# A change to a kernel

A Trainium2 kernel in raw Bass. Each change is traced through the code before it is run; then its result is given, and at the end why.

## The inputs

From the reference program:

~~~python
kernel_name = 'mk_adaln_d1_jaxref_r8_f70f1d'
~~~

The reference program's inputs, by name, type and shape:

~~~text
L0_attn_q: float32 [16, 256, 128]
L0_attn_Wq: float32 [128, 128]
L0_attn_bq: float32 [128]
L0_attn_Wk: float32 [128, 128]
L0_attn_bk: float32 [128]
L0_attn_Wv: float32 [128, 128]
L0_attn_bv: float32 [128]
L0_attn_Wo: float32 [128, 128]
L0_attn_bo: float32 [128]
L0_attn_rel_table: float32 [129, 8]
L0_ffn_rw1: float32 [128, 512]
L0_ffn_rb1: float32 [512]
L0_ffn_rw2: float32 [512, 8]
L0_ffn_rb2: float32 [8]
L0_ffn_w1: float32 [8, 128, 512]
L0_ffn_b1: float32 [8, 512]
L0_ffn_w2: float32 [8, 512, 128]
L0_ffn_b2: float32 [8, 128]
L0_c: float32 [16, 128]
L0_wmod: float32 [128, 768]
~~~

## The kernel

This version passes the check below. Parts that the changes do not touch are left out, as marked.

~~~python
import concourse.bass as bass
from concourse import mybir
from contextlib import ExitStack
B, S, E = 16, 256, 128
H, D = 16, 8
REL = 64
HID, EXP = 512, 8
EPS = 1e-5
TT = B * S // 128
JB = S // 128
FP = mybir.dt.float32
FR = mybir.dt.float32r
U32 = mybir.dt.uint32
ALU = mybir.AluOpType
ACT = mybir.ActivationFunctionType
AX = mybir.AxisListType
def rep(ap, axis, n):
    shape = list(ap.shape)
    shape.insert(axis, n)
    return ap.unsqueeze(axis).broadcast_to(shape)
HG = H // 4
PAIRS = H // 2
STEPS = B * PAIRS
AHEAD = 6
SLOTS = 8
STAGES = 4
RINGS = 4
RW = 3 * REL
PITCH = 320
BASES = (2 * REL - 1, 0)
COLS = (0, S - RW)
FIRST = slice(0, 4)
REST = slice(4, TT)
LAST = 4
LATE = B - 2
START = 7
M_SLOTS = ((("q23", 1),), (("logits", -3), ("v", 1)), (("k01", 1),), (("k23", 1),),
           (("y", -1), ("nh", 2)), (("u01", -2),), (("u23", -2),), (("q01", 2),))
X_SLOTS = ((), (), (("rows", -3),), (("turn", -2),), (("back", -2),), (), (("t", -1),), (("rank", -3),))
BY_ACT = ("y", "nh", "back")
M_OF, X_OF = {}, {}
M_DONE, X_DONE = {}, {}
# ... lines 43 to 58 left out
def so_far(done, b, p):
    n = PAIRS * b + p + 1
    at = n // PAIRS, n % PAIRS
    return done[at] if at in done else done["end"]
CT = 512
CHUNKS = B * S // CT
CK = CT // 128
EARLY = slice(0, 2 * CK)
LATER = slice(2 * CK, TT)
HK = HID // 128
TOKENS = B * S
ET = 384
EK = ET // 128
MOST = -(-TOKENS // ET)
AREA = TOKENS + ET
ROW = E + 1
JOBS = (2 * TOKENS + EXP * (ET - 1)) // ET
UNUSED = EXP * AREA
NO_ROW = 2 * TOKENS
def program(nc, q, Wq, bq, Wk, bk, Wv, bv, Wo, bo, rel, rw1, rb1, rw2, rb2, w1, b1, w2, b2, c,
            wmod, out):
    x_v = q.rearrange("b (n p) e -> p (b n) e", p=128)
    out_v = out.rearrange("b (n p) e -> p (b n) e", p=128)
    with ExitStack() as ctx:
        def sb(name, shape, dt=FP):
            return ctx.enter_context(nc.sbuf_tensor(name, shape, dt))
        X = sb("X", [128, TT, E])
        ident = sb("ident", [128, 128])
        modT = sb("modT", [128, 6, B])
        mv = sb("mv", [128, TT, 2])
        rstd = sb("rstd", [128, TT])
# ... lines 90 to 93 left out
        b1T = sb("b1T", [128, EXP, HK])
        b2T = sb("b2T", [128, EXP])
        rows = sb("rows", [128, 2, RINGS, 2, ROW])
        slot_u = sb("slot_u", [128, 2, TT], U32)
        earlier = sb("earlier", [128, TT + 1, EXP])
        ones = sb("ones", [128, 128])
        p2 = sb("p2", [128, TT])
        firstrow = sb("firstrow", [128, JOBS], U32)
        expert = sb("expert", [128, JOBS], U32)
        fill = sb("fill", [128, EK, ROW])
        slots_d = nc.dram_tensor("slots_d", (UNUSED + ET, ROW), FP, kind="Internal").ap()
        filled = ctx.enter_context(nc.semaphore("filled"))
        sent = [ctx.enter_context(nc.semaphore(f"sent{k}")) for k in range(RINGS)]
# ... lines 107 to 110 left out
                 (b1T[:], b1.rearrange("x (k p) -> p x k", p=128)),
                 (b2T[:], b2.rearrange("x p -> p x"))]
        pairs_d = nc.dram_tensor("pairs_d", (EXP, 2, 128, 2, HID), FP, kind="Internal").ap()
        attention(nc, x_v, X, ident, modT, mv, rstd, Wq, bq, Wk, bk, Wv, bv, Wo, bo, rel, c, wmod,
                  ahead, rw1_s, rb1T, rw2_s, rb2T, w1, w2, pairs_d, rows, slot_u, earlier, ones,
                  slots_d, sent, p2, firstrow, expert, fill, filled)
        mixture(nc, X, ident, modT, pairs_d, b1T, b2T, out_v, slots_d, sent, p2, firstrow, expert, filled)
def past(engine, semaphore, count):
    if not isinstance(count, int) or count > 0:
        engine.wait_ge(semaphore, count)
def shifted(b, p, n):
    return b + (p + n) // PAIRS, (p + n) % PAIRS
def before(b, p):
    return shifted(b, p, -1)
def shifted_hg(b, g):
    return b + g // HG, g % HG
def attention(nc, x_v, X, ident, modT, mv, rstd, Wq, bq, Wk, bk, Wv, bv, Wo, bo, rel, c, wmod,
              ahead, rw1_s, rb1T, rw2_s, rb2T, w1, w2, pairs_d, rows, slot_u, earlier, ones,
              slots_d, sent, p2, firstrow, expert, fill, filled):
    ctx = ExitStack()
    with ctx:
        def t(name, shape, dt=FP):
            return ctx.enter_context(nc.sbuf_tensor(name, shape, dt))
        dist_d = nc.dram_tensor("dist_d", (SLOTS, 2, 2, 128, PITCH), FP, kind="Internal").ap()
        dist_rows = dist_d.rearrange("s h q i c -> s i (h q) c")
        dist_flat = dist_d.rearrange("s h q i c -> s q h (i c)")
        Wqk_in = t("Wqk_in", [128, 2, E])
        Wqk = t("Wqk", [128, 2, H, 4, D])
        b_in = t("b_in", [1, 2, E])
        b_row = t("b_row", [1, 2, H, 4, D])
# ... lines 141 to 162 left out
        tmp = t("tmp", [128, TT])
        nrm = t("nrm", [128, 2, E])
        hT = t("hT", [128, S])
        xqk = t("xqk", [128, 4, 2, S])
        part = t("part", [128, 2, S], FR)
        Qst = t("Qst", [128, 2, HG, S], FR)
        Kst = t("Kst", [128, 2, HG, S], FR)
        V = t("V", [128, 2, JB, HG, 4, HG, D])
        stage = t("stage", [128, STAGES, 2, 2, RW])
        bias = t("bias", [128, SLOTS, 2, 2, S])
        NS = t("NS", [128, 2, 2, 2, S])
        nmax = t("nmax", [128, 2, 4])
        P = t("P", [128, 2, 2, 2, S])
        lsum = t("lsum", [128, 2, 2, 4, HG])
        linv = t("linv", [128, 2, 4, HG])
        linvD = t("linvD", [128, 2, 4, HG, D])
        PT = t("PT", [128, 2, 4, 2 * S])
        lrow = t("lrow", [128, S])
        zeros = t("zeros", [128, PITCH - RW])
        ctxT = t("ctxT", [128, S])
# ... lines 183 to 203 left out
        both = t("both", [128, 4, EXP])
# ... lines 205 to 207 left out
        v12 = t("v12", [128, 2, TT])
# ... lines 209 to 223 left out
        first_f = t("first_f", [128, JOBS])
        def pt(name, shape):
            return ctx.enter_context(nc.psum_tensor(name, shape, FP))
        psS = pt("psS", [128, 2, 512])
        psD = pt("psDist", [128, 2, 512])
        psT = pt("psT", [128, 2, 512])
        psO = pt("psO", [128, 512])
        psM = pt("psM", [128, 512])
        spare = psD[:, :, 2 * RW:2 * RW + 128]
        def sm(name):
            return ctx.enter_context(nc.semaphore(name))
        c_in, x_first, x_rest, wmod_in, qk_in, b_rows_in, weights_in, rel_in, ahead_in, cleared, pads_zero = (
            sm("c_in"), sm("x_first"), sm("x_rest"), sm("wmod_in"), sm("qk_in"), sm("b_rows_in"),
            sm("weights_in"), sm("rel_in"), sm("ahead_in"), sm("cleared"),
# ... lines 238 to 264 left out
        W_DMAS = 1 + 4 + 4 + 1
        def pad(engine, experts):
            engine.wait_ge(table, 1)
            for x in experts:
                n = engine.value_load(cnt_u[0:1, x:x + 1], min_val=0, max_val=TOKENS)
                engine.dma_start(slots_d[bass.ds(n + AREA * x, ET), :].rearrange("(p k) e -> p k e", p=128),
                                 fill[:]).then_inc(filled, 16)
        block = ctx.enter_context(nc.Block())
        @block.sync
        def _(sp):
            sp.dma_start(relB[:], rel[128:129, :]).then_inc(rel_in, 16)
            sp.dma_start(c_s[:], c).then_inc(c_in, 16)
            sp.dma_start(X[:, FIRST, :], x_v[:, FIRST, :]).then_inc(x_first, 16)
            for k, v in enumerate((bq, bk)):
                sp.dma_start(b_in[:, k, :], v.rearrange("(a e) -> a e", a=1)).then_inc(b_rows_in, 16)
# ... lines 280 to 291 left out
            def write(b, n):
                sp.wait_ge(dist_out, PAIRS * b + n + 1)
                past(sp, bias_in[n], 32 * b)
                sp.dma_start(dist_rows[n, :, :, 0:RW],
                             stage[:, n % STAGES, :, :, :].rearrange("p h q c -> p (h q) c")).then_inc(written[n], 16)
            def read(b, n):
                sp.wait_ge(written[n], 16 * b + 16)
                past(sp, max_done, 4 * (PAIRS * b + n) - 4 * SLOTS + 4)
                for q in range(2):
                    at = BASES[q]
                    src = dist_flat[n, q][:, at:at + 128 * (PITCH - 1)].rearrange("h (i c) -> i h c", c=PITCH - 1)
                    sp.dma_start(bias[:, n, :, q, COLS[q]:COLS[q] + RW], src[:, :, 0:RW]).then_inc(bias_in[n], 16)
            def load_piece(n):
                past(sp, pair_done, n)
                x, k = n // 2, n % 2
                src = w2[x].rearrange("(k p) e -> p k e", p=128) if k else w1[x].rearrange("p (k e) -> p k e", k=HK)
                sp.dma_start(raw[:].rearrange("p (k e) -> p k e", k=HK), src).then_inc(raw_in, 16)
            def store_piece(n):
                sp.wait_ge(pair_done, n + 1)
                sp.dma_start(pairs_d[n // 2, n % 2], pair[:].bitcast(FP)).then_inc(pair_out, 16)
# ... lines 312 to 345 left out
            def then(i):
                i.then_inc(pool_link, 1)
                links["n"] += 1
                pool.wait_ge(pool_link, links["n"])
# ... lines 350 to 358 left out
            def normalise(b):
                at = slice(2 * b, 2 * b + 2)
                then(pool.tensor_tensor(nrm[:], X[:, at, :], mv[:, at, 0:1].broadcast_to([128, 2, E]), ALU.subtract))
                pool.tensor_tensor(nrm[:], nrm[:], rep(rstd[:, at], 2, E), ALU.mult).then_inc(nrm_done, 1)
            def split_piece(n):
                pool.wait_ge(raw_in, 16 * n + 16)
                past(pool, pair_out, 16 * n)
                pool.tensor_tensor(pair[:, 0, :], raw[:], one[:], ALU.mult).then_inc(pair_high, 1)
                pool.wait_ge(pair_high, n + 1)
                pool.tensor_tensor(pair[:, 1, :], raw[:], pair[:, 0, :].bitcast(FP), ALU.subtract)\
                    .then_inc(pair_done, 1)
# ... lines 370 to 396 left out
            def widen(b):
                pool.wait_ge(linv_done, b + 1)
                past(pool, ctx_full, b)
                pool.tensor_copy(linvD[:].rearrange("p q a g d -> p (q a g) d"),
                                 rep(linv[:].rearrange("p q a g -> p (q a g)"), 2, D)).then_inc(linv_wide, 1)
# ... lines 402 to 413 left out
            def mix(r, half):
                pool.wait_ge(squashed, 2 * r + half + 1)
                at = slice(2 * half, 2 * half + 2)
                pool.tensor_tensor(th[:, at, :], z[:, at, :], th[:, at, :], ALU.mult).then_inc(mix_done, 1)
            def fill_rows(r):
                pool.wait_ge(x_act, so_far(X_DONE, r + 2, 4)[2])
                pool.tensor_copy(rows[:, 1, r % RINGS, :, 0:E], rows[:, 0, r % RINGS, :, 0:E])
                pool.tensor_copy(rows[:, :, r % RINGS, :, E:ROW].rearrange("p j k a -> p j (k a)"),
                                 token[:, :, 2 * r:2 * r + 2]).then_inc(moved, 1)
            def send(r):
                pool.wait_ge(slotted, r // 2 + 1)
                pool.wait_ge(moved, r + 1)
                for j in range(2):
                    for k in range(2):
                        n = 2 * r + k
                        pool.indirect_dma_start(
                            out=slots_d,
                            out_offset=bass.IndirectOffsetOnAxis(ap=slot_u[:, j, n:n + 1], axis=0),
                            in_=rows[:, j, r % RINGS, k, :], in_offset=None).then_inc(sent[r % RINGS], 16)
# ... lines 433 to 507 left out
            def gather(b, p):
                s = PAIRS * b + p
                for h in range(2):
                    act.wait_ge(turned, 2 * s + h + 1)
                    if p % 2 == 0 and h == 0:
                        past(act, values_done, HG * b + p // 2 - 1)
                    act.activation(PT[:, (p // 2) % 2, 2 * (p % 2) + h, :], psT[:, h, :], ACT.Copy)\
                        .then_inc(pt_done, 1)
# ... lines 516 to 523 left out
            def squash(r, half):
                act.wait_ge(m_dve, so_far(M_DONE, r + 2, 5 + half)[1])
                at = slice(2 * half, 2 * half + 2)
                act.activation(th[:, at, :], z[:, at, :], ACT.Tanh, scale=0.5).then_inc(squashed, 1)
            def sums(b):
                act.wait_ge(ctx_full, b + 1)
                past(act, ctx_done, b)
                act.activation(lrow[:], psO[:, S:2 * S], ACT.Copy).then_inc(lrow_done, 1)
            def back(r):
                past(act, sent[r % RINGS], 64 * (r // RINGS))
                act.activation(rows[:, 0, r % RINGS, :, 0:E], spare, ACT.Copy).then_inc(x_act, 1)
# ... lines 535 to 655 left out
            def spare_taken(b, p):
                past(pe, x_dve, X_DONE[b, p][1])
                past(pe, x_act, X_DONE[b, p][2])
# ... lines 659 to 708 left out
            def spread_l(b):
                pe.wait_ge(linv_wide, b + 1)
                for q in range(2):
                    mm = pe.transpose(psO[:, S + 128 * q:S + 128 * q + 128],
                                      linvD[:, q, :, :, :].rearrange("p a g d -> p (a g d)"), ident[:])
                mm.then_inc(ctx_full, 1)
# ... lines 715 to 759 left out
        def _(dve):
            linked = {"n": 0}
            def then(i):
                i.then_inc(link, 1)
                linked["n"] += 1
                dve.wait_ge(link, linked["n"])
# ... lines 766 to 833 left out
            def first(name, n, b, bank):
                dve.wait_ge(job_full, n + 1)
                take(name, b, bank).then_inc(job_done, 1)
# ... lines 837 to 853 left out
            def put_out(n, bank):
                p = n % PAIRS
                dve.wait_ge(dist_done, n + 1)
                if n >= STAGES:
                    dve.wait_ge(written[(n - STAGES) % SLOTS], 16 * ((n - STAGES) // SLOTS) + 16)
                dve.tensor_copy(stage[:, p % STAGES, :, :, :],
                                bank[:, :, 0:2 * RW].rearrange("p h (q c) -> p h q c", q=2)).then_inc(dist_out, 1)
            def moments(first, last):
                for n in range(first, last):
                    i = dve.bn_stats(stats[:, n, :], X[:, n, :])
                return i
# ... lines 865 to 905 left out
            def inverses(b):
                dve.wait_ge(exp_done, 4 * PAIRS * (b + 1))
                past(dve, linv_wide, b)
                dve.reciprocal(linv[:], lsum[:, b % 2, :, :, :]).then_inc(linv_done, 1)
            def context(b):
                dve.wait_ge(lrow_done, b + 1)
                if b > 0:
                    dve.wait_ge(m_full, so_far(M_DONE, b, 4)[0])
                dve.tensor_tensor(ctxT[:], psO[:, 0:S], lrow[:], ALU.mult).then_inc(ctx_done, 1)
            def halve():
                dve.wait_ge(ahead_in, 16 * len(ahead))
                dve.tensor_scalar(rw2_s[:], rw2_s[:], 0.5, None, ALU.mult).then_inc(halved, 1)
                dve.wait_ge(consts_done, 1)
                dve.tensor_scalar(least[:], until[:], 0.0, 1.2e-38, ALU.is_le, ALU.mult)
                dve.memset(places[:, 0:1], 0.0)
                then(dve.memset(places[:, 1:2], 1.0))
            def mix(r, half):
                dve.wait_ge(squashed, 2 * r + half + 1)
                at = slice(2 * half, 2 * half + 2)
                dve.tensor_tensor(th[:, at, :], z[:, at, :], th[:, at, :], ALU.mult).then_inc(mix_late, 1)
# ... lines 926 to 946 left out
            def moments_again(r):
                dve.wait_ge(x_dve, so_far(X_DONE, r + 1, 6)[1])
                past(dve, norm2_done, r)
                for k in range(2):
                    i = dve.bn_stats(stats2[:, k, :], X[:, 2 * r + k, :])
                i.then_inc(measured, 1)
            def variance(r):
                dve.wait_ge(measured, 2 * r + 1)
                for k in range(2):
                    i = dve.bn_aggr(mv2[:, k, :], stats2[:, k, :])
                i.then_inc(measured, 1)
            def slots(m, n):
                if n == 0:
                    dve.wait_ge(x_dve, so_far(X_DONE, 2 * m + 4, 7)[1])
                    dve.tensor_reduce(slot_f[:], slot_c[:], AX.X, ALU.add).then_inc(slot_link, 1)
                else:
                    dve.wait_ge(slot_link, m + 1)
                    dve.tensor_copy(slot_u[:, :, 4 * m:4 * m + 4], slot_f[:]).then_inc(slotted, 1)
# ... lines 965 to 977 left out
                def link_up(n):
                    if chosen_m is not None and 3 <= p <= 5:
                        choose(chosen_m, 3 * (p - 3) + n)
                    elif slotted_m is not None and p == 0 and n < 2:
                        slots(slotted_m, n)
# ... lines 983 to 1039 left out
            dve.tensor_scalar(ex[:], ex[:], float(EXP - 1), None, ALU.min)
            then(dve.tensor_scalar(first_f[:], first_f[:], float(UNUSED), None, ALU.min))
            dve.tensor_copy(expert[:], ex[:])
            dve.tensor_copy(firstrow[:], first_f[:])
            then(dve.tensor_tensor(vals[:], chosen[:], rep(logit[:], 1, 2), ALU.mult))
            then(dve.tensor_reduce(v12[:], vals[:], AX.X, ALU.add))
            dve.tensor_tensor(p2[:], v12[:, 1, :], v12[:, 0, :], ALU.subtract)
def statistics(then, dve, X, mv, stats, tiles):
    for n in range(tiles.start, tiles.stop):
        i = dve.bn_stats(stats[:, n, :], X[:, n, :])
    then(i)
    for n in range(tiles.start, tiles.stop):
        i = dve.bn_aggr(mv[:, n, :], stats[:, n, :])
    then(i)
def inverse(then, dve, rstd, mv, tmp, tiles):
    then(dve.reciprocal(rstd[:, tiles], rstd[:, tiles]))
    newton(then, dve, rstd[:, tiles], mv[:, tiles, 1], tmp[:, tiles])
def newton(then, dve, r, v, tmp):
    then(dve.tensor_tensor(tmp, r, r, ALU.mult))
    then(dve.tensor_tensor(tmp, tmp, v, ALU.mult))
    then(dve.tensor_scalar(tmp, tmp, -0.5, 1.5, ALU.mult, ALU.add))
    then(dve.tensor_tensor(r, r, tmp, ALU.mult))
def mixture(nc, X, ident, modT, pairs_d, b1T, b2T, out_v, slots_d, sent, p2, firstrow, expert, filled):
    with ExitStack() as ctx:
        def t(name, shape, dt=FP):
            return ctx.enter_context(nc.sbuf_tensor(name, shape, dt))
        def sm(name):
            return ctx.enter_context(nc.semaphore(name))
        results_d = nc.dram_tensor("results_d", (2 * TOKENS, E), FP, kind="Internal").ap()
        p1 = t("p1", [128, TT])
        y = t("y", [128, 2, EK, E])
        row_u = t("row_u", [128, JOBS, EK], U32)
        y_sent = [sm("y_sent0"), sm("y_sent1")]
        experts(nc, ident, slots_d, results_d, pairs_d, b1T, b2T, firstrow, expert, y, row_u, sent,
                filled, y_sent)
        combine(nc, X, ident, modT, results_d, p1, p2, y_sent, out_v)
def experts(nc, ident, slots_d, results_d, pairs_d, b1T, b2T, firstrow, expert, y, row_u, sent,
            filled, y_sent):
    with ExitStack() as ctx:
        def t(name, shape, dt=FP):
            return ctx.enter_context(nc.sbuf_tensor(name, shape, dt))
        def pt(name, shape):
            return ctx.enter_context(nc.psum_tensor(name, shape, FP))
        def sm(name):
            return ctx.enter_context(nc.semaphore(name))
        x = t("x", [128, 2, EK, ROW])
        wUp = t("wUp", [128, 2, 2, HID], FR)
        wDown = t("wDown", [128, 2, 2, HID], FR)
        xH = t("xH", [128, 2, ET], FR)
        xL = t("xL", [128, 2, ET], FR)
        F = t("F", [128, HK, ET])
        FH = t("FH", [128, 2, HK, ET], FR)
        FL = t("FL", [128, 2, HK, ET], FR)
        yT = t("yT2", [128, 2, ET])
        psX = pt("psX", [128, 512])
        psH = pt("psH", [128, 2, 512])
        psD = pt("psD", [128, 2, 512])
        psY = pt("psY", [128, 2, 512])
        x_in = [sm("x_in0"), sm("x_in1")]
        up_in = [sm("up_in0"), sm("up_in1")]
        down_in = [sm("down_in0"), sm("down_in1")]
        x_turned, x_high, x_low, rows_known = sm("x_turned"), sm("x_high"), sm("x_low"), sm("rows_known")
        up, silu, high, low, down, y_biased, y_turned, y_rows = (
            sm("up"), sm("silu"), sm("high"), sm("low"), sm("down"), sm("y_biased"), sm("y_turned"),
            sm("y_rows"))
        block = ctx.enter_context(nc.Block())
        def of_tile(engine, j):
            return engine.value_load(expert[0:1, j:j + 1], min_val=0, max_val=EXP - 1)
        def arrivals(j):
            return 16 * (j // 2) + 16
        @block.sync
        def _(sp):
            def load_x(j):
                past(sp, x_turned, j - 1)
                past(sp, rows_known, j - 1)
                n = sp.value_load(firstrow[0:1, j:j + 1], min_val=0, max_val=UNUSED)
                sp.dma_start(x[:, j % 2, :, :], slots_d[bass.ds(n, ET), :].rearrange(
                    "(p k) e -> p k e", p=128)).then_inc(x_in[j % 2], 16)
            def load_w(j, n, w, used, count, arrived):
                e = of_tile(sp, j)
                past(sp, used, count)
                sp.dma_start(w[:, j % 2, :, :].bitcast(FP), pairs_d[bass.ds(e, 1), n].rearrange("a p s h -> p (a s) h"))\
                    .then_inc(arrived[j % 2], 16)
            for k in range(RINGS):
                sp.wait_ge(sent[k], 16 * 4 * B // RINGS)
            sp.wait_ge(filled, 16 * (EXP + 1))
            load_x(0)
            load_w(0, 0, wUp, up, 0, up_in)
            load_x(1)
            load_w(0, 1, wDown, down, 0, down_in)
            for n, w, arrived in ((0, wUp, up_in), (1, wDown, down_in)):
                load_w(1, n, w, up, 0, arrived)
            for j in range(2, JOBS + 2):
                if j < JOBS:
                    load_x(j)
                if 2 <= j - 1 < JOBS:
                    load_w(j - 1, 0, wUp, up, HK * (j - 2), up_in)
                if 2 <= j - 2 < JOBS:
                    load_w(j - 2, 1, wDown, down, j - 3, down_in)
        @block.gpsimd
        def _(pool):
            def send(j):
                pool.wait_ge(y_rows, j + 1)
                for k in range(EK):
                    pool.indirect_dma_start(
                        out=results_d,
                        out_offset=bass.IndirectOffsetOnAxis(ap=row_u[:, j, k:k + 1], axis=0),
                        in_=y[:, j % 2, k, :], in_offset=None, bounds_check=2 * TOKENS - 1,
                        oob_is_err=False).then_inc(y_sent[j % 2], 16)
            for j in range(JOBS):
                send(j)
        @block.scalar
        def _(act):
            def split_x(j):
                act.wait_ge(x_turned, j + 1)
                past(act, up, HK * (j - 1))
                act.activation(xH[:, j % 2, :], psX[:, 0:ET], ACT.Copy).then_inc(x_high, 1)
            def rows(j):
                act.wait_ge(y_turned, j + 1)
                past(act, y_sent[j % 2], 16 * EK * (j // 2))
                act.activation(y[:, j % 2, :, :], psY[:, j % 2, 0:ET].rearrange("p (k e) -> p k e", k=EK),
                               ACT.Copy).then_inc(y_rows, 1)
            def unit(j, k, e):
                act.wait_ge(up, HK * j + k + 1)
                past(act, low, HK * (j - 1) + k + 1)
                act.activation(F[:, k, :], psH[:, k % 2, 0:ET], ACT.Silu,
                               bias=b1T[:, bass.ds(e, 1), k:k + 1].rearrange("p a k -> p (a k)"))\
                    .then_inc(silu, 1)
            def split_f(j, k):
                act.wait_ge(silu, HK * j + k + 1)
                if k == 0:
                    past(act, down, j - 1)
                act.activation(FH[:, j % 2, k, :], F[:, k, :], ACT.Copy).then_inc(high, 1)
            split_x(0)
            for j in range(JOBS + 2):
                if j < JOBS:
                    e = of_tile(act, j)
                    for k in range(HK):
                        unit(j, k, e)
                        if k == 1 and j + 1 < JOBS:
                            split_x(j + 1)
                        if k > 0:
                            split_f(j, k - 1)
                    split_f(j, HK - 1)
                if j >= 2:
                    rows(j - 2)
        @block.tensor
        def _(pe):
            def turn_x(j):
                pe.wait_ge(x_in[j % 2], arrivals(j))
                past(pe, x_high, j)
                past(pe, x_low, j)
                for k in range(EK):
                    mm = pe.transpose(psX[:, 128 * k:128 * k + 128], x[:, j % 2, k, 0:E], ident[:])
                mm.then_inc(x_turned, 1)
            def turn_y(j):
                pe.wait_ge(y_biased, j + 1)
                past(pe, y_rows, j - 1)
                for i in range(EK):
                    at = slice(128 * i, 128 * i + 128)
                    mm = pe.transpose(psY[:, j % 2, at], yT[:, j % 2, at], ident[:])
                mm.then_inc(y_turned, 1)
            def go_up(j, k):
                if k == 0:
                    pe.wait_ge(up_in[j % 2], arrivals(j))
                    pe.wait_ge(x_low, j + 1)
                past(pe, silu, HK * j + k - 1)
                par, at = j % 2, slice(128 * k, 128 * k + 128)
                out = psH[:, k % 2, 0:ET]
                pe.matmul(out, wUp[:, par, 0, at], xH[:, par, :], start=True, stop=False)
                pe.matmul(out, wUp[:, par, 0, at], xL[:, par, :], start=False, stop=False)
                pe.matmul(out, wUp[:, par, 1, at], xH[:, par, :], start=False, stop=True).then_inc(up, 1)
            def go_down(j):
                pe.wait_ge(down_in[j % 2], arrivals(j))
                pe.wait_ge(low, HK * j + HK)
                past(pe, y_biased, j - 1)
                par = j % 2
                out = psD[:, par, 0:ET]
                for k in range(HK):
                    at = slice(128 * k, 128 * k + 128)
                    pe.matmul(out, wDown[:, par, 0, at], FH[:, par, k, :], start=(k == 0), stop=False)
                    pe.matmul(out, wDown[:, par, 0, at], FL[:, par, k, :], start=False, stop=False)
                    mm = pe.matmul(out, wDown[:, par, 1, at], FH[:, par, k, :], start=False, stop=(k == HK - 1))
                mm.then_inc(down, 1)
            turn_x(0)
            for j in range(JOBS + 2):
                if j < JOBS:
                    for k in range(HK):
                        go_up(j, k)
                        if k == 1 and j + 1 < JOBS:
                            turn_x(j + 1)
                if j >= 2:
                    turn_y(j - 2)
                if 0 <= j - 1 < JOBS:
                    go_down(j - 1)
        @block.vector
        def _(dve):
            def split_x(j):
                dve.wait_ge(x_high, j + 1)
                past(dve, up, HK * (j - 1))
                dve.tensor_copy(row_u[:, j, :], x[:, j % 2, :, E:ROW].rearrange("p k a -> p (k a)"))\
                    .then_inc(rows_known, 1)
                dve.tensor_tensor(xL[:, j % 2, :], psX[:, 0:ET], xH[:, j % 2, :].bitcast(FP), ALU.subtract)\
                    .then_inc(x_low, 1)
            def split_f(j, k):
                dve.wait_ge(high, HK * j + k + 1)
                if k == 0:
                    past(dve, down, j - 1)
                dve.tensor_tensor(FL[:, j % 2, k, :], F[:, k, :], FH[:, j % 2, k, :].bitcast(FP), ALU.subtract)\
                    .then_inc(low, 1)
            def add_bias(j):
                e = of_tile(dve, j)
                dve.wait_ge(down, j + 1)
                past(dve, y_turned, j - 1)
                dve.tensor_scalar(yT[:, j % 2, :], psD[:, j % 2, 0:ET], b2T[:, bass.ds(e, 1)], None,
                                  ALU.add).then_inc(y_biased, 1)
            split_x(0)
            for j in range(JOBS + 2):
                if j >= 2:
                    add_bias(j - 2)
                if j < JOBS:
                    for k in range(HK):
                        if k == 1 and j + 1 < JOBS:
                            split_x(j + 1)
                        split_f(j, k)
def combine(nc, X, ident, modT, results_d, p1, p2, y_sent, out_v):
    with ExitStack() as ctx:
        def t(name, shape, dt=FP):
            return ctx.enter_context(nc.sbuf_tensor(name, shape, dt))
        def sm(name):
            return ctx.enter_context(nc.semaphore(name))
        y1 = t("y1", [128, TT, E])
        y2 = t("y2", [128, TT, E])
        gbR = t("gbR", [B, E])
        gbB = t("gbB", [128, B, E])
        psG = ctx.enter_context(nc.psum_tensor("psG", [128, 2, 512], FP))
        psL = ctx.enter_context(nc.psum_tensor("psL", [128, 512], FP))
        loaded = [sm(f"loaded{c}") for c in range(CHUNKS)]
        probs, weighted, summed, gated, added, stored = (
            sm("probs"), sm("weighted"), sm("summed"), sm("gated"), sm("added"), sm("stored"))
        gates_turned, gates_out, gate_rows, gates_wide = (
            sm("gates_turned"), sm("gates_out"), sm("gate_rows"), sm("gates_wide"))
        block = ctx.enter_context(nc.Block())
        @block.sync
        def _(sp):
            for par in range(2):
                sp.wait_ge(y_sent[par], 16 * EK * ((JOBS + 1 - par) // 2))
            for c in range(CHUNKS):
                at = slice(CK * c, CK * c + CK)
                for j, y in enumerate((y1, y2)):
                    src = results_d[TOKENS * j:TOKENS * j + TOKENS, :].rearrange("(n p) e -> p n e", p=128)
                    sp.dma_start(y[:, at, :], src[:, at, :]).then_inc(loaded[c], 16)
            for c in range(CHUNKS):
                at = slice(CK * c, CK * c + CK)
                sp.wait_ge(added, c + 1)
                sp.dma_start(out_v[:, at, :], y2[:, at, :]).then_inc(stored, 16)
            sp.wait_ge(stored, 16 * CHUNKS)
        @block.scalar
        def _(act):
            act.activation(p2[:], p2[:], ACT.Exp).then_inc(probs, 1)
            act.wait_ge(gates_turned, 1)
            act.activation(gbR[:], psL[0:B, 0:E], ACT.Copy).then_inc(gates_out, 1)
            for g in range(B * E // 512):
                act.wait_ge(gate_rows, g + 1)
                act.activation(gbB[:, 4 * g:4 * g + 4, :].rearrange("p b e -> p (b e)"),
                               psG[:, g % 2, :], ACT.Copy).then_inc(gates_wide, 1)
            act.wait_ge(probs, 4)
            for c in range(CHUNKS):
                act.wait_ge(loaded[c], 32)
                for k in range(CK):
                    n = CK * c + k
                    i = act.activation(y1[:, n, :], y1[:, n, :], ACT.Copy, scale=p1[:, n:n + 1])
                i.then_inc(weighted, 1)
        @block.tensor
        def _(pe):
            pe.transpose(psL[0:B, 0:E], modT[:, 5, :], ident[:]).then_inc(gates_turned, 1)
            pe.wait_ge(gates_out, 1)
            for g in range(B * E // 512):
                past(pe, gates_wide, g - 1)
                for k in range(4):
                    b = 4 * g + k
                    mm = pe.matmul(psG[:, g % 2, 128 * k:128 * k + 128],
                                   ident[0:B, b:b + 1].broadcast_to([B, 128]), gbR[:],
                                   start=True, stop=True)
                mm.then_inc(gate_rows, 1)
        @block.vector
        def _(dve):
            dve.wait_ge(probs, 1)
            dve.tensor_scalar(p1[:], p2[:], 1.0, None, ALU.add).then_inc(probs, 1)
            dve.wait_ge(probs, 2)
            dve.reciprocal(p1[:], p1[:]).then_inc(probs, 1)
            dve.wait_ge(probs, 3)
            dve.tensor_tensor(p2[:], p2[:], p1[:], ALU.mult).then_inc(probs, 1)
            dve.wait_ge(probs, 4)
            for c in range(CHUNKS):
                at = slice(CK * c, CK * c + CK)
                dve.wait_ge(weighted, c + 1)
                for k in range(CK):
                    n = CK * c + k
                    i = dve.scalar_tensor_tensor(out=y2[:, n, :], in0=y2[:, n, :], scalar=p2[:, n:n + 1],
                                                 in1=y1[:, n, :], op0=ALU.mult, op1=ALU.add)
                i.then_inc(summed, 1)
                dve.wait_ge(summed, c + 1)
                dve.wait_ge(gates_wide, c // 2 + 1)
                yb = y2[:, at, :].rearrange("p (b k) e -> p b k e", b=2)
                dve.tensor_tensor(yb, yb, rep(gbB[:, 2 * c:2 * c + 2, :], 2, 2), ALU.mult)\
                    .then_inc(gated, 1)
        @block.gpsimd
        def _(pool):
            for c in range(CHUNKS):
                at = slice(CK * c, CK * c + CK)
                pool.wait_ge(gated, c + 1)
                pool.tensor_tensor(y2[:, at, :], y2[:, at, :], X[:, at, :], ALU.add).then_inc(added, 1)
_INS = ['L0_attn_q', 'L0_attn_Wq', 'L0_attn_bq', 'L0_attn_Wk', 'L0_attn_bk', 'L0_attn_Wv',
        'L0_attn_bv', 'L0_attn_Wo', 'L0_attn_bo', 'L0_attn_rel_table', 'L0_ffn_rw1', 'L0_ffn_rb1',
        'L0_ffn_rw2', 'L0_ffn_rb2', 'L0_ffn_w1', 'L0_ffn_b1', 'L0_ffn_w2', 'L0_ffn_b2', 'L0_c',
        'L0_wmod']
_OUTS = [((16, 256, 128), 'float32')]
def kernel(**inputs):
# ... lines 1359 to 1364 left out
    for name in _INS:
        a = _np.ascontiguousarray(inputs[name])
        arrays[f"in_{name}_dram"] = a
        args.append(nc.dram_tensor(f"in_{name}_dram", a.shape, _mybir.dt.from_np(a.dtype), kind="ExternalInput").ap())
    for i, (shape, dtype) in enumerate(_OUTS):
        dt = _mybir.dt.from_np(_np.dtype(dtype))
        args.append(nc.dram_tensor(f"out_{i}_dram", shape, dt, kind="ExternalOutput").ap())
# ... lines 1372 to 1375 left out
~~~

## The check

Each version is built for the chip and then run in the instruction-level simulator with its race detector on. The run must end, and the outputs must be finite and agree with the reference within bounds. A version can fail by a data race, a semaphore race, a deadlock, NaN or inf, wrong values, a read of memory that it has not written, or a refusal by the build. The simulator fills memory that was never written with NaN and refuses most reads of bytes that still belong to an earlier tile.

## Change 1, to the kernel above

~~~diff
--- before.py
+++ after.py
@@ -111,10 +111,15 @@
                  (b1T[:], b1.rearrange("x (k p) -> p x k", p=128)),
                  (b2T[:], b2.rearrange("x p -> p x"))]
         pairs_d = nc.dram_tensor("pairs_d", (EXP, 2, 128, 2, HID), FP, kind="Internal").ap()
-        attention(nc, x_v, X, ident, modT, mv, rstd, Wq, bq, Wk, bk, Wv, bv, Wo, bo, rel, c, wmod,
+        block = ctx.enter_context(nc.Block())
+        def sm(name):
+            return ctx.enter_context(nc.semaphore(name))
+        planned = sm("planned")
+        attention(nc, block, sm, planned, x_v, X, ident, modT, mv, rstd, Wq, bq, Wk, bk, Wv, bv, Wo, bo, rel, c, wmod,
                   ahead, rw1_s, rb1T, rw2_s, rb2T, w1, w2, pairs_d, rows, slot_u, earlier, ones,
                   slots_d, sent, p2, firstrow, expert, fill, filled)
-        mixture(nc, X, ident, modT, pairs_d, b1T, b2T, out_v, slots_d, sent, p2, firstrow, expert, filled)
+        mixture(nc, block, sm, planned, X, ident, modT, pairs_d, b1T, b2T, out_v, slots_d, sent, p2, firstrow,
+                expert, filled)
 def past(engine, semaphore, count):
     if not isinstance(count, int) or count > 0:
         engine.wait_ge(semaphore, count)
@@ -124,7 +129,7 @@
     return shifted(b, p, -1)
 def shifted_hg(b, g):
     return b + g // HG, g % HG
-def attention(nc, x_v, X, ident, modT, mv, rstd, Wq, bq, Wk, bk, Wv, bv, Wo, bo, rel, c, wmod,
+def attention(nc, block, sm, planned, x_v, X, ident, modT, mv, rstd, Wq, bq, Wk, bk, Wv, bv, Wo, bo, rel, c, wmod,
               ahead, rw1_s, rb1T, rw2_s, rb2T, w1, w2, pairs_d, rows, slot_u, earlier, ones,
               slots_d, sent, p2, firstrow, expert, fill, filled):
     ctx = ExitStack()
@@ -134,6 +139,16 @@
         dist_d = nc.dram_tensor("dist_d", (SLOTS, 2, 2, 128, PITCH), FP, kind="Internal").ap()
         dist_rows = dist_d.rearrange("s h q i c -> s i (h q) c")
         dist_flat = dist_d.rearrange("s h q i c -> s q h (i c)")
+        bias = t("bias", [128, SLOTS, 2, 2, S])
+        PT = t("PT", [128, 2, 4, 2 * S])
+        P = t("P", [128, 2, 2, 2, S])
+        NS = t("NS", [128, 2, 2, 2, S])
+        Qst = t("Qst", [128, 2, HG, S], FR)
+        Kst = t("Kst", [128, 2, HG, S], FR)
+        xqk = t("xqk", [128, 4, 2, S])
+        stage = t("stage", [128, STAGES, 2, 2, RW])
+        V = t("V", [128, 2, JB, HG, 4, HG, D])
+        part = t("part", [128, 2, S], FR)
         Wqk_in = t("Wqk_in", [128, 2, E])
         Wqk = t("Wqk", [128, 2, H, 4, D])
         b_in = t("b_in", [1, 2, E])
@@ -163,20 +178,10 @@
         tmp = t("tmp", [128, TT])
         nrm = t("nrm", [128, 2, E])
         hT = t("hT", [128, S])
-        xqk = t("xqk", [128, 4, 2, S])
-        part = t("part", [128, 2, S], FR)
-        Qst = t("Qst", [128, 2, HG, S], FR)
-        Kst = t("Kst", [128, 2, HG, S], FR)
-        V = t("V", [128, 2, JB, HG, 4, HG, D])
-        stage = t("stage", [128, STAGES, 2, 2, RW])
-        bias = t("bias", [128, SLOTS, 2, 2, S])
-        NS = t("NS", [128, 2, 2, 2, S])
         nmax = t("nmax", [128, 2, 4])
-        P = t("P", [128, 2, 2, 2, S])
         lsum = t("lsum", [128, 2, 2, 4, HG])
         linv = t("linv", [128, 2, 4, HG])
         linvD = t("linvD", [128, 2, 4, HG, D])
-        PT = t("PT", [128, 2, 4, 2 * S])
         lrow = t("lrow", [128, S])
         zeros = t("zeros", [128, PITCH - RW])
         ctxT = t("ctxT", [128, S])
@@ -230,8 +235,6 @@
         psO = pt("psO", [128, 512])
         psM = pt("psM", [128, 512])
         spare = psD[:, :, 2 * RW:2 * RW + 128]
-        def sm(name):
-            return ctx.enter_context(nc.semaphore(name))
         c_in, x_first, x_rest, wmod_in, qk_in, b_rows_in, weights_in, rel_in, ahead_in, cleared, pads_zero = (
             sm("c_in"), sm("x_first"), sm("x_rest"), sm("wmod_in"), sm("qk_in"), sm("b_rows_in"),
             sm("weights_in"), sm("rel_in"), sm("ahead_in"), sm("cleared"),
@@ -269,7 +272,6 @@
                 n = engine.value_load(cnt_u[0:1, x:x + 1], min_val=0, max_val=TOKENS)
                 engine.dma_start(slots_d[bass.ds(n + AREA * x, ET), :].rearrange("(p k) e -> p k e", p=128),
                                  fill[:]).then_inc(filled, 16)
-        block = ctx.enter_context(nc.Block())
         @block.sync
         def _(sp):
             sp.dma_start(relB[:], rel[128:129, :]).then_inc(rel_in, 16)
@@ -1040,10 +1042,10 @@
             dve.tensor_scalar(ex[:], ex[:], float(EXP - 1), None, ALU.min)
             then(dve.tensor_scalar(first_f[:], first_f[:], float(UNUSED), None, ALU.min))
             dve.tensor_copy(expert[:], ex[:])
-            dve.tensor_copy(firstrow[:], first_f[:])
+            dve.tensor_copy(firstrow[:], first_f[:]).then_inc(planned, 1)
             then(dve.tensor_tensor(vals[:], chosen[:], rep(logit[:], 1, 2), ALU.mult))
             then(dve.tensor_reduce(v12[:], vals[:], AX.X, ALU.add))
-            dve.tensor_tensor(p2[:], v12[:, 1, :], v12[:, 0, :], ALU.subtract)
+            dve.tensor_tensor(p2[:], v12[:, 1, :], v12[:, 0, :], ALU.subtract).then_inc(planned, 1)
 def statistics(then, dve, X, mv, stats, tiles):
     for n in range(tiles.start, tiles.stop):
         i = dve.bn_stats(stats[:, n, :], X[:, n, :])
@@ -1059,29 +1061,25 @@
     then(dve.tensor_tensor(tmp, tmp, v, ALU.mult))
     then(dve.tensor_scalar(tmp, tmp, -0.5, 1.5, ALU.mult, ALU.add))
     then(dve.tensor_tensor(r, r, tmp, ALU.mult))
-def mixture(nc, X, ident, modT, pairs_d, b1T, b2T, out_v, slots_d, sent, p2, firstrow, expert, filled):
-    with ExitStack() as ctx:
-        def t(name, shape, dt=FP):
-            return ctx.enter_context(nc.sbuf_tensor(name, shape, dt))
-        def sm(name):
-            return ctx.enter_context(nc.semaphore(name))
-        results_d = nc.dram_tensor("results_d", (2 * TOKENS, E), FP, kind="Internal").ap()
-        p1 = t("p1", [128, TT])
-        y = t("y", [128, 2, EK, E])
-        row_u = t("row_u", [128, JOBS, EK], U32)
-        y_sent = [sm("y_sent0"), sm("y_sent1")]
-        experts(nc, ident, slots_d, results_d, pairs_d, b1T, b2T, firstrow, expert, y, row_u, sent,
-                filled, y_sent)
-        combine(nc, X, ident, modT, results_d, p1, p2, y_sent, out_v)
-def experts(nc, ident, slots_d, results_d, pairs_d, b1T, b2T, firstrow, expert, y, row_u, sent,
-            filled, y_sent):
+def mixture(nc, block, sm, planned, X, ident, modT, pairs_d, b1T, b2T, out_v, slots_d, sent, p2, firstrow,
+            expert, filled):
     with ExitStack() as ctx:
         def t(name, shape, dt=FP):
             return ctx.enter_context(nc.sbuf_tensor(name, shape, dt))
         def pt(name, shape):
             return ctx.enter_context(nc.psum_tensor(name, shape, FP))
-        def sm(name):
-            return ctx.enter_context(nc.semaphore(name))
+        results_d = nc.dram_tensor("results_d", (2 * TOKENS, E), FP, kind="Internal").ap()
+        p1 = t("p1", [128, TT])
+        y = t("y", [128, 2, EK, E])
+        row_u = t("row_u", [128, JOBS, EK], U32)
+        y1 = t("y1", [128, TT, E])
+        y2 = t("y2", [128, TT, E])
+        gbR = t("gbR", [B, E])
+        y_sent = [sm("y_sent0"), sm("y_sent1")]
+        loaded = [sm(f"loaded{c}") for c in range(CHUNKS)]
+        probs, weighted, summed, gated, added, stored = (
+            sm("probs"), sm("weighted"), sm("summed"), sm("gated"), sm("added"), sm("stored"))
+        gates_turned, gates_out, gates_wide = sm("gates_turned"), sm("gates_out"), sm("gates_wide")
         x = t("x", [128, 2, EK, ROW])
         wUp = t("wUp", [128, 2, 2, HID], FR)
         wDown = t("wDown", [128, 2, 2, HID], FR)
@@ -1095,6 +1093,7 @@
         psH = pt("psH", [128, 2, 512])
         psD = pt("psD", [128, 2, 512])
         psY = pt("psY", [128, 2, 512])
+        psL = pt("psL", [128, 512])
         x_in = [sm("x_in0"), sm("x_in1")]
         up_in = [sm("up_in0"), sm("up_in1")]
         down_in = [sm("down_in0"), sm("down_in1")]
@@ -1102,11 +1101,13 @@
         up, silu, high, low, down, y_biased, y_turned, y_rows = (
             sm("up"), sm("silu"), sm("high"), sm("low"), sm("down"), sm("y_biased"), sm("y_turned"),
             sm("y_rows"))
-        block = ctx.enter_context(nc.Block())
         def of_tile(engine, j):
             return engine.value_load(expert[0:1, j:j + 1], min_val=0, max_val=EXP - 1)
         def arrivals(j):
             return 16 * (j // 2) + 16
+        def gate(b, n):
+            at = slice(128 * (b % 4), 128 * (b % 4) + 128 * n)
+            return (psH, psD)[b // 8][:, b % 8 // 4, at].rearrange("p (b e) -> p b e", b=n)
         @block.sync
         def _(sp):
             def load_x(j):
@@ -1120,13 +1121,14 @@
                 past(sp, used, count)
                 sp.dma_start(w[:, j % 2, :, :].bitcast(FP), pairs_d[bass.ds(e, 1), n].rearrange("a p s h -> p (a s) h"))\
                     .then_inc(arrived[j % 2], 16)
+            sp.wait_ge(planned, 1)
+            load_w(0, 0, wUp, up, 0, up_in)
+            load_w(0, 1, wDown, down, 0, down_in)
             for k in range(RINGS):
                 sp.wait_ge(sent[k], 16 * 4 * B // RINGS)
             sp.wait_ge(filled, 16 * (EXP + 1))
             load_x(0)
-            load_w(0, 0, wUp, up, 0, up_in)
             load_x(1)
-            load_w(0, 1, wDown, down, 0, down_in)
             for n, w, arrived in ((0, wUp, up_in), (1, wDown, down_in)):
                 load_w(1, n, w, up, 0, arrived)
             for j in range(2, JOBS + 2):
@@ -1136,6 +1138,18 @@
                     load_w(j - 1, 0, wUp, up, HK * (j - 2), up_in)
                 if 2 <= j - 2 < JOBS:
                     load_w(j - 2, 1, wDown, down, j - 3, down_in)
+            for par in range(2):
+                sp.wait_ge(y_sent[par], 16 * EK * ((JOBS + 1 - par) // 2))
+            for c in range(CHUNKS):
+                at = slice(CK * c, CK * c + CK)
+                for j, dst in enumerate((y1, y2)):
+                    src = results_d[TOKENS * j:TOKENS * j + TOKENS, :].rearrange("(n p) e -> p n e", p=128)
+                    sp.dma_start(dst[:, at, :], src[:, at, :]).then_inc(loaded[c], 16)
+            for c in range(CHUNKS):
+                at = slice(CK * c, CK * c + CK)
+                sp.wait_ge(added, c + 1)
+                sp.dma_start(out_v[:, at, :], y2[:, at, :]).then_inc(stored, 16)
+            sp.wait_ge(stored, 16 * CHUNKS)
         @block.gpsimd
         def _(pool):
             def send(j):
@@ -1148,6 +1162,10 @@
                         oob_is_err=False).then_inc(y_sent[j % 2], 16)
             for j in range(JOBS):
                 send(j)
+            for c in range(CHUNKS):
+                at = slice(CK * c, CK * c + CK)
+                pool.wait_ge(gated, c + 1)
+                pool.tensor_tensor(y2[:, at, :], y2[:, at, :], X[:, at, :], ALU.add).then_inc(added, 1)
         @block.scalar
         def _(act):
             def split_x(j):
@@ -1170,6 +1188,20 @@
                 if k == 0:
                     past(act, down, j - 1)
                 act.activation(FH[:, j % 2, k, :], F[:, k, :], ACT.Copy).then_inc(high, 1)
+            def weighted_part(c):
+                act.wait_ge(loaded[c], 32)
+                if c == 0:
+                    act.wait_ge(x_low, JOBS)
+                past(act, summed, c - 1)
+                for k in range(CK):
+                    n = CK * c + k
+                    i = act.activation((psX, psL)[c % 2][:, E * k:E * k + E], y1[:, n, :], ACT.Copy,
+                                       scale=p1[:, n:n + 1])
+                i.then_inc(weighted, 1)
+            act.wait_ge(planned, 2)
+            act.activation(p2[:], p2[:], ACT.Exp).then_inc(probs, 1)
+            act.wait_ge(gates_turned, 1)
+            act.activation(gbR[:], psL[0:B, 0:E], ACT.Copy).then_inc(gates_out, 1)
             split_x(0)
             for j in range(JOBS + 2):
                 if j < JOBS:
@@ -1183,6 +1215,10 @@
                     split_f(j, HK - 1)
                 if j >= 2:
                     rows(j - 2)
+            act.wait_ge(probs, 4)
+            act.wait_ge(gates_out, 1)
+            for c in range(CHUNKS):
+                weighted_part(c)
         @block.tensor
         def _(pe):
             def turn_x(j):
@@ -1221,6 +1257,8 @@
                     pe.matmul(out, wDown[:, par, 0, at], FL[:, par, k, :], start=False, stop=False)
                     mm = pe.matmul(out, wDown[:, par, 1, at], FH[:, par, k, :], start=False, stop=(k == HK - 1))
                 mm.then_inc(down, 1)
+            pe.wait_ge(planned, 2)
+            pe.transpose(psL[0:B, 0:E], modT[:, 5, :], ident[:]).then_inc(gates_turned, 1)
             turn_x(0)
             for j in range(JOBS + 2):
                 if j < JOBS:
@@ -1232,6 +1270,14 @@
                     turn_y(j - 2)
                 if 0 <= j - 1 < JOBS:
                     go_down(j - 1)
+            pe.wait_ge(gates_out, 1)
+            pe.wait_ge(silu, HK * JOBS)
+            pe.wait_ge(y_biased, JOBS)
+            for b in range(B):
+                mm = pe.matmul(gate(b, 1)[:, 0, :], ident[0:B, b:b + 1].broadcast_to([B, 128]), gbR[:],
+                               start=True, stop=True)
+                if b % 2:
+                    mm.then_inc(gates_wide, 1)
         @block.vector
         def _(dve):
             def split_x(j):
@@ -1253,6 +1299,12 @@
                 past(dve, y_turned, j - 1)
                 dve.tensor_scalar(yT[:, j % 2, :], psD[:, j % 2, 0:ET], b2T[:, bass.ds(e, 1)], None,
                                   ALU.add).then_inc(y_biased, 1)
+            dve.wait_ge(probs, 1)
+            dve.tensor_scalar(p1[:], p2[:], 1.0, None, ALU.add).then_inc(probs, 1)
+            dve.wait_ge(probs, 2)
+            dve.reciprocal(p1[:], p1[:]).then_inc(probs, 1)
+            dve.wait_ge(probs, 3)
+            dve.tensor_tensor(p2[:], p2[:], p1[:], ALU.mult).then_inc(probs, 1)
             split_x(0)
             for j in range(JOBS + 2):
                 if j >= 2:
@@ -1262,74 +1314,6 @@
                         if k == 1 and j + 1 < JOBS:
                             split_x(j + 1)
                         split_f(j, k)
-def combine(nc, X, ident, modT, results_d, p1, p2, y_sent, out_v):
-    with ExitStack() as ctx:
-        def t(name, shape, dt=FP):
-            return ctx.enter_context(nc.sbuf_tensor(name, shape, dt))
-        def sm(name):
-            return ctx.enter_context(nc.semaphore(name))
-        y1 = t("y1", [128, TT, E])
-        y2 = t("y2", [128, TT, E])
-        gbR = t("gbR", [B, E])
-        gbB = t("gbB", [128, B, E])
-        psG = ctx.enter_context(nc.psum_tensor("psG", [128, 2, 512], FP))
-        psL = ctx.enter_context(nc.psum_tensor("psL", [128, 512], FP))
-        loaded = [sm(f"loaded{c}") for c in range(CHUNKS)]
-        probs, weighted, summed, gated, added, stored = (
-            sm("probs"), sm("weighted"), sm("summed"), sm("gated"), sm("added"), sm("stored"))
-        gates_turned, gates_out, gate_rows, gates_wide = (
-            sm("gates_turned"), sm("gates_out"), sm("gate_rows"), sm("gates_wide"))
-        block = ctx.enter_context(nc.Block())
-        @block.sync
-        def _(sp):
-            for par in range(2):
-                sp.wait_ge(y_sent[par], 16 * EK * ((JOBS + 1 - par) // 2))
-            for c in range(CHUNKS):
-                at = slice(CK * c, CK * c + CK)
-                for j, y in enumerate((y1, y2)):
-                    src = results_d[TOKENS * j:TOKENS * j + TOKENS, :].rearrange("(n p) e -> p n e", p=128)
-                    sp.dma_start(y[:, at, :], src[:, at, :]).then_inc(loaded[c], 16)
-            for c in range(CHUNKS):
-                at = slice(CK * c, CK * c + CK)
-                sp.wait_ge(added, c + 1)
-                sp.dma_start(out_v[:, at, :], y2[:, at, :]).then_inc(stored, 16)
-            sp.wait_ge(stored, 16 * CHUNKS)
-        @block.scalar
-        def _(act):
-            act.activation(p2[:], p2[:], ACT.Exp).then_inc(probs, 1)
-            act.wait_ge(gates_turned, 1)
-            act.activation(gbR[:], psL[0:B, 0:E], ACT.Copy).then_inc(gates_out, 1)
-            for g in range(B * E // 512):
-                act.wait_ge(gate_rows, g + 1)
-                act.activation(gbB[:, 4 * g:4 * g + 4, :].rearrange("p b e -> p (b e)"),
-                               psG[:, g % 2, :], ACT.Copy).then_inc(gates_wide, 1)
-            act.wait_ge(probs, 4)
-            for c in range(CHUNKS):
-                act.wait_ge(loaded[c], 32)
-                for k in range(CK):
-                    n = CK * c + k
-                    i = act.activation(y1[:, n, :], y1[:, n, :], ACT.Copy, scale=p1[:, n:n + 1])
-                i.then_inc(weighted, 1)
-        @block.tensor
-        def _(pe):
-            pe.transpose(psL[0:B, 0:E], modT[:, 5, :], ident[:]).then_inc(gates_turned, 1)
-            pe.wait_ge(gates_out, 1)
-            for g in range(B * E // 512):
-                past(pe, gates_wide, g - 1)
-                for k in range(4):
-                    b = 4 * g + k
-                    mm = pe.matmul(psG[:, g % 2, 128 * k:128 * k + 128],
-                                   ident[0:B, b:b + 1].broadcast_to([B, 128]), gbR[:],
-                                   start=True, stop=True)
-                mm.then_inc(gate_rows, 1)
-        @block.vector
-        def _(dve):
-            dve.wait_ge(probs, 1)
-            dve.tensor_scalar(p1[:], p2[:], 1.0, None, ALU.add).then_inc(probs, 1)
-            dve.wait_ge(probs, 2)
-            dve.reciprocal(p1[:], p1[:]).then_inc(probs, 1)
-            dve.wait_ge(probs, 3)
-            dve.tensor_tensor(p2[:], p2[:], p1[:], ALU.mult).then_inc(probs, 1)
             dve.wait_ge(probs, 4)
             for c in range(CHUNKS):
                 at = slice(CK * c, CK * c + CK)
@@ -1337,19 +1321,13 @@
                 for k in range(CK):
                     n = CK * c + k
                     i = dve.scalar_tensor_tensor(out=y2[:, n, :], in0=y2[:, n, :], scalar=p2[:, n:n + 1],
-                                                 in1=y1[:, n, :], op0=ALU.mult, op1=ALU.add)
+                                                 in1=(psX, psL)[c % 2][:, E * k:E * k + E], op0=ALU.mult,
+                                                 op1=ALU.add)
                 i.then_inc(summed, 1)
                 dve.wait_ge(summed, c + 1)
-                dve.wait_ge(gates_wide, c // 2 + 1)
+                dve.wait_ge(gates_wide, c + 1)
                 yb = y2[:, at, :].rearrange("p (b k) e -> p b k e", b=2)
-                dve.tensor_tensor(yb, yb, rep(gbB[:, 2 * c:2 * c + 2, :], 2, 2), ALU.mult)\
-                    .then_inc(gated, 1)
-        @block.gpsimd
-        def _(pool):
-            for c in range(CHUNKS):
-                at = slice(CK * c, CK * c + CK)
-                pool.wait_ge(gated, c + 1)
-                pool.tensor_tensor(y2[:, at, :], y2[:, at, :], X[:, at, :], ALU.add).then_inc(added, 1)
+                dve.tensor_tensor(yb, yb, rep(gate(2 * c, 2), 2, 2), ALU.mult).then_inc(gated, 1)
 _INS = ['L0_attn_q', 'L0_attn_Wq', 'L0_attn_bq', 'L0_attn_Wk', 'L0_attn_bk', 'L0_attn_Wv',
         'L0_attn_bv', 'L0_attn_Wo', 'L0_attn_bo', 'L0_attn_rel_table', 'L0_ffn_rw1', 'L0_ffn_rb1',
         'L0_ffn_rw2', 'L0_ffn_rb2', 'L0_ffn_w1', 'L0_ffn_b1', 'L0_ffn_w2', 'L0_ffn_b2', 'L0_c',
~~~

### Trace

1. Hunks in order.
   - `program`: one outer `nc.Block()`, a shared `sm`, and semaphore `planned`.
   - `attention`: takes `block`, `sm`; ten large tensors move to the front; its own `sm` and block go.
   - List end: `firstrow` and `p2` writes each increment `planned`.
   - `mixture`: absorbs `experts` and `combine`; `psL` joins the expert PSUM tensors; `gbB`, `psG`, `gate_rows` go; `gate()` maps batches onto `psH`/`psD`.
   - SP: `load_w(0, ...)` moves ahead of the `sent`/`filled` waits; result loads and stores are appended.
   - Pool: final add appended.
   - Act: Exp and `gbR` copy first; `weighted_part` into `psX`/`psL` last.
   - PE: gate transpose first, 16 gate matmuls last.
   - DVE: probabilities first; sums read PSUM; `gates_wide` wait is `c + 1`.

2. With the block boundary gone, mixture tensors reuse attention bytes on live queues. Which bytes? Attention, relative: bias 0-32768, PT to 49152, P to 57344, NS to 65536, Qst to 73728, Kst to 81920, xqk to 90112, stage to 102400. Mixture: JOBS = 11256 // 384 = 29. p1 to 128, y to 3200, row_u to 3548, y1 to 19936, y2 to 36320, gbR to 36832, x to 39928, wUp to 48128, wDown to 56320, xH to 59392, xL to 62464, F to 68608, FH to 80896, FL to 93184, yT to 96256. If both start at the same base and pack in order, everything stays under 102400, within the moved tensors. The other attention tensors, such as `chosen`, `vals` and `token`, are not touched.

3. Are those tensors dead at `planned` = 1? The job list needs the counts of all tokens, hence logits, context, values and scores of the last batch. Stage is read by the `write` DMAs, which `read` waits for through `written[n]`; bias then passes through `bias_in` to its consumer. Several consumers are in left-out lines, but the data dependence of the last batch runs through each tensor. SP waits `planned` 1 before writing wUp over PT and wDown over PT/P. Act and PE wait `planned` 2. DVE writes p1 after `probs` 1. The pool's first mixture access waits on `y_rows`. The overlay is ordered.

4. `expert` is copied just before the `firstrow` copy that increments `planned`. VectorE is strict FIFO, and an increment on the later instruction covers the earlier one here, as in `moments_again`. SP's `value_load` of both is covered. Act loads `expert` after `planned` 2. `p2` is incremented by its own writer, then rewritten by Exp on Act.

5. `load_w(0, ...)` reads pairs_d. Does SP know the last `store_piece` landed? `split_piece` waits only for earlier stores, 16*n. Any final `pair_out` wait would be in left-out lines; the moved loads formerly followed `sent` and `filled`, neither of which counts those stores. Not decidable from printed lines.

6. PSUM: attention has psS 0-1, psD 2-3, psT 4-5, psO 6, psM 7. Mixture has psX 0, psH 1-2, psD 3-4, psY 5-6, psL 7: exactly eight banks. The psL transpose follows `planned` 2, after the last psM result was consumed. Act copies it to gbR after `gates_turned`.

7. `weighted_part`. c=0 waits `loaded[0]` 32 and `x_low` 29, so the last DVE read of psX is over; Act's own last psX read preceded it. c=1 writes psL, whose gate read is complete by `gates_out` 1. c=2 waits `summed` 1 (chunk 0 read), c=7 waits `summed` 6 (chunks 0 to 5). The other bank is the one DVE may be reading. Each chunk is 4*128 = 512 fp32, one bank. The output is fp32, legal for ScalarE.

8. DVE sums: one PSUM input, y2 in SBUF, p2 a [P,1] scalar. y2's arrival reaches DVE through `weighted`, since Act waits for 32 on `loaded[c]`. `summed` c+1 separates the in-place gate multiply, which again has one PSUM input. Shapes: `gate(2c, 2)` is [128,2,128], `rep` gives [128,2,2,128], matching yb.

9. Gate matmuls. b=0..3 fill psH bank 0, 4..7 psH bank 1, 8..15 psD. PE waits `silu` 116 and `y_biased` 29, the final reads of both tensors. `gates_wide` rises at b=1,3,...,15, reaching 8; chunk c needs c+1, so bytes 2c and 2c+1 are written.

10. Does PE write the same bank while DVE reads? Chunk 0 needs only `gates_wide` 1, and b=2,3 share its bank. The bytes are disjoint, but no wait orders b=2,3 before chunk 0. The Trainium skill says a simultaneous TensorE write and VectorE read of one bank and quadrant collide. In time: after turn_y(28), PE goes straight to 16 small matmuls, while chunk 0 needs Act's `rows(28)`, three indirect DMAs into `y_sent`, a load from results_d, four activations and four vector operations. Each DMA has about 2 µs of fixed cost, so the matmuls should be over long before. A hazard by semaphores, very unlikely as an actual overlap.

11. Final counts: `y_sent` 48*15 and 48*14 agree with 29 jobs. results_d loads follow them. Pool's add waits `gated`; stores wait `added`; SP ends on `stored` 128.

12. Deadlock? Act waits for `planned` 2, then the PE transpose, which needs only `planned` 2. DVE gets `probs` 1 from Act, then `split_x(0)` waits Act's `x_high`, issued after gbR. SP's new loads need only `planned`. PE's tail waits concern completed work. No cycle.

13. Semaphores now live to the end; 37 or so more are added to an attention set that is partly left out, against the 256 on the core, of which some are reserved. They also leave the stack before the block; printed lines show no clear attached to that. Space does not grow beyond the attention phase.

14. Weighing: overlay, counts, operands and shapes close. Remaining risks are the unordered same-bank pair of step 10 and the unseen `pair_out` wait of step 5. The riskiest new access is the early wUp/wDown load over PT and P, closed by `sp.wait_ge(planned, 1)`. A pass is expected, with a data race as the alternative.

Verdict before the run: it passes the check (chance of passing: 70 in 100).

### Result

The version failed with a data race.

~~~text
PsumBankConflict: PSUM bank conflict (core 0): DVE READ(psH) and the earlier PE WRITE(psH) both use PSUM bank 1, partitions 0-31, and nothing orders them: the earlier instruction is PE instruction #4030 and engine DVE is only synchronized with PE instructions through #4028.
Prior Instruction I-16543 :  PE Matmult out=[dt.float32@psH_set+384:[[1024, 128], [1, 128]]] in=[dt.float32@gbR_set:[[128, 16], [1, 128]], dt.float32@ident_set+3:[[128, 16], [0, 128]]] start_tensor_calc=True stop_tensor_calc=True tile_size=(32, 128) tile_position=(0, 0)  update:S[gates_wide]++1
Current Instruction I-17407 : DVE TensorTensor wait:S[gates_wide]>=1 out=[dt.float32@y2_set:[[4096, 128], [1, 512]]] in=[dt.float32@y2_set:[[4096, 128], [1, 512]], dt.float32@psH_set:[[1024, 128], [128, 2], [0, 2], [1, 128]]] op=AluOpType.mult  update:S[gated]++1
~~~

## Trying a fix

Step 10 found this fault. DVE's wait `gates_wide` >= 1 reaches PE #4028, batch 1, while #4030 writes batch 3 at `psH` offset 384, also bank 1. The wait must count both increments of each four-batch bank, for every chunk pair.

~~~diff
--- before.py
+++ after.py
@@ -1326,5 +1326,5 @@
                 i.then_inc(summed, 1)
                 dve.wait_ge(summed, c + 1)
-                dve.wait_ge(gates_wide, c + 1)
+                dve.wait_ge(gates_wide, 2 * (c // 2) + 2)
                 yb = y2[:, at, :].rearrange("p (b k) e -> p b k e", b=2)
                 dve.tensor_tensor(yb, yb, rep(gate(2 * c, 2), 2, 2), ALU.mult).then_inc(gated, 1)
~~~

Chunks 0 and 1 now wait for 2, chunks 2 and 3 for 4, then 6 and 8, so each read follows the last PE write of its bank. PE reaches 8 without depending on these reads, so no deadlock arises. The remaining PSUM accesses are ordered through `silu`, `y_biased`, `x_low`, `summed` and other counts such as `weighted` and `gates_out`. The stop may have hidden a later fault in the tail or one that rests on left-out lines, but a pass is much more likely. Chance of passing: 91 in 100.

The patched version passed the check.

The pass confirms that the new count orders the gate reads well enough for the check, and that no further fault showed in the tail; it says nothing of a chip, where the patched version was not run. The patch cures the fault. It gives up only the overlap in which chunks 0, 2, 4 and 6 could start on a half-filled bank. No other printed place needs the same mending.

## Why change 1 failed

The order has to cover the bank, not the columns: disjoint columns of one bank still conflict between two engines. The message applies that rule, and the Trainium skill's PSUM page states it for the chip, where a TensorE write and a VectorE read of one bank and quadrant in the same cycle raise `PSUM_COLLISION`. Before the change, `gate_rows` rose only after a bank of `psG` was full, and DVE read the SBUF copy `gbB`.

The trace in hindsight. Step 10 found the exact pair: "no wait orders b=2,3 before chunk 0". It then discounted the pair because "the matmuls should be over long before", and step 14 forecast a pass. That let elapsed time count as order. Step 14 also calls the early `wUp`/`wDown` load the riskiest new access, though step 10 had already found an access with no order at all. The check has a race detector on, which judges by synchronization, so `if b % 2:` beside `c + 1` was enough to forecast a failure.

Step 9 says "bytes 2c and 2c+1"; these are batches, and it checked only that they were written, not the rest of their bank.

A recount confirms the 29 jobs, the `y_sent` counts and the 37 semaphores made in `mixture`, to which `planned` adds one. Step 5's doubt about `pair_out` concerns an order that the patched version keeps, and the check did not object to it.

To carry over. When a change makes one engine access a PSUM bank directly that another engine fills in several instructions, as VectorE and TensorE do here, check that every one of those instructions into that bank and quadrant is ordered before or after the access, not just those that write the columns read. Do not let estimated timing stand in for a semaphore.
